# A change to a kernel

A Trainium2 kernel in raw Bass. Each change is traced through the code before it is run; then its result is given, and at the end why.

## The inputs

From the reference program:

~~~python
kernel_name = 'mk_xattn_ffn_d4_seqx_r8_81a8c9'
~~~

The reference program's inputs, by name, type and shape:

~~~text
x: float32 [8, 128, 512]
ctx_4096: float32 [8, 128, 512]
itok_BxS2_0_2047: int32 [8, 128]
mask_1x1xSxS2_ff0: float32 [1, 1, 128, 128]
L0_xattn_Wq: float32 [512, 512]
L0_xattn_Wk: float32 [512, 128]
L0_xattn_Wv: float32 [512, 128]
L0_xattn_Wo: float32 [512, 512]
L0_ffn_gate_t: int32 [1792, 512]
L0_ffn_up_t: int32 [1792, 512]
L0_ffn_down_t: int32 [512, 1792]
L0_ffn_gate_s: float32 [1792]
L0_ffn_up_s: float32 [1792]
L0_ffn_down_s: float32 [512]
L1_xattn_Wq: float32 [512, 4096]
L1_xattn_Wk: float32 [512, 1024]
L1_xattn_Wv: float32 [512, 1024]
L1_xattn_Wo: float32 [4096, 512]
L1_xattn_q_norm_w: float32 [128]
L1_xattn_k_norm_w: float32 [128]
L1_ffn_router_w: float32 [8, 512]
L1_ffn_router_b: float32 [8]
L1_ffn_A: float32 [8, 16, 512]
L1_ffn_Bm: float32 [8, 512, 16]
L2_xattn_Wq: float32 [512, 512]
L2_xattn_Wk: float32 [512, 128]
L2_xattn_Wv: float32 [512, 128]
L2_xattn_Wo: float32 [512, 512]
L2_ffn_W_gate: float32 [512, 8]
L2_ffn_b_gate: float32 [8]
L2_ffn_W_e: float32 [8, 512, 512]
L2_ffn_b_e: float32 [8, 512]
L3_xattn_q_proj_w: float32 [4096, 512]
L3_xattn_k_proj_w: float32 [1024, 512]
L3_xattn_v_proj_w: float32 [1024, 512]
L3_xattn_o_proj_w: float32 [512, 4096]
L3_xattn_q_norm_w: float32 [128]
L3_xattn_k_norm_w: float32 [128]
L3_ffn_base_w: float32 [512, 512]
L3_ffn_base_b: float32 [512]
L3_ffn_A: float32 [64, 512]
L3_ffn_B: float32 [16, 512, 64]
L3_ffn_router_w: float32 [16, 512]
~~~

## The kernel

This version passes the check below. Parts that the changes do not touch are left out, as marked.

~~~python
from contextlib import ExitStack
import numpy as np
import concourse.bass as bass
from concourse import mybir
F32 = mybir.dt.float32
F16 = mybir.dt.float16
BF16 = mybir.dt.bfloat16
I32 = mybir.dt.int32
U32 = mybir.dt.uint32
ALU = mybir.AluOpType
ACT = mybir.ActivationFunctionType
AXX = mybir.AxisListType.X
P = 128
B = 8
S = 128
# ... lines 16 to 19 left out
HPG = 4
ND = 16
# ... lines 22 to 29 left out
UNSCALE = 1.0 / WSCALE
QKV = DC * (HPG * P) + DC * 2 * P
WOUT = HPG * D
MAX_SCALE = 64.0
# ... lines 34 to 42 left out
for _name, _n in (("ident", P), ("max_head", HPG), ("iota", 16), ("gate_s", FC), ("up_s", FC),
# ... lines 44 to 48 left out
def weight_items():
    items, qkv, out = [], 0, 0
    def a(name, i, n, scaled=True):
        nonlocal qkv
        items.append((name, i, n, "qkv", qkv, scaled))
        qkv += 1
    def o(name, i, n, scaled=True):
        nonlocal out
        items.append((name, i, n, "out", out, scaled))
# ... lines 58 to 87 left out
    return items
ITEMS = weight_items()
NUMBER = {(name, i): k for k, (name, i, *_rest) in enumerate(ITEMS)}
PIECES = 4
# ... lines 92 to 98 stand in the diff
def piece_of(k, p):
    w = ITEMS[k][2] // PIECES
    return slice(p * w, (p + 1) * w)
CTX_AT = {0: (1,), 3: (2,), 4: (3,), 6: (4, 5), 7: (6, 7)}
# ... lines 103 to 109 stand in the diff
def ffn0_pieces(v):
    j, q = divmod(v, 4)
    if j + 1 < FP:
        k = NUMBER["w_ffn0", j + 1]
# ... lines 114 to 147 left out
TILES, LATE = (2, 1), (0, 1)
# ... lines 149 to 157 left out
NARROW_LOADS = [{b: NUMBER[item] + 2 for item, b in t.items()} for t in (
# ... lines 159 to 173 left out
def build(nc, ins, out):
    ctx = ExitStack()
    with ctx:
        def sb(name, shape, dt):
            return ctx.enter_context(nc.sbuf_tensor(name, [P] + shape, dt))
        def sem(name):
            return ctx.enter_context(nc.semaphore(name))
# ... lines 181 to 225 left out
        ropek_a, ropek_b = sb("ropek_a", [P], F32), sb("ropek_b", [P], F32)
        posf = sb("posf", [B], F32)
        angle, turns, red = (sb(n, [B, 2, 8], F32) for n in ("angle", "turns", "red"))
# ... lines 229 to 235 stand in the diff
        max_parts = sb("max_parts", [4 * P], F16)
        max_slots = max_parts[:, :].rearrange("p (c s m j h t) -> p s j t m c h", s=4, m=2, j=2, h=HPG, t=2)[:, 3, 0]
        bd_flat = bd_lo[:, :, :].rearrange("p a b -> p (a b)")
# ... lines 239 to 244 left out
        def max_rows(b):
            return q_home[b % 3][96:128, :].rearrange("p (c h t) -> p h c t", c=4, h=HPG)
        q_parts = hid_flat[:, :].bitcast(F16)
        p16 = hid_flat[:, :].bitcast(F16)
        def p_part(part, h, tiles):
            at = part * tiles * HPG * S
            return p16[:, at:at + tiles * HPG * S].rearrange("p (j h t) -> p j h t", j=tiles, h=HPG)[:, :, h, :]
        def p_turned_slot(s, tiles):
            return 0 if tiles == 2 else s % 2 * 2 * HPG * S
        def p_turned_part(s, part, j, tiles):
            at = p_turned_slot(s, tiles) + (part * tiles + j) * HPG * S
            return pT_flat[:, at:at + HPG * S]
        k_parts = squares[:, 0:512].bitcast(F16)
        q_part_slots = q_parts.rearrange("p (c s m d) -> p s m c d", m=2, s=4, d=ND)
# ... lines 259 to 298 left out
        bank = [ctx.enter_context(nc.psum_tensor(f"bank{i}", [P, 512], F32)) for i in range(8)]
        Q, KV, S0, S1, PT0, PT1, O, Y = range(8)
# ... lines 301 to 304 left out
        def gate_unit(v):
            j, ch, hf = v // 4, v // 2 % 2, v % 2
# ... lines 307 to 309 left out
        def s_bank(b, g):
            return bank[(S0, KV, PT0, PT1)[g % 4] if b == 0 else (S0, KV if g < 4 else Q)[g % 2]]
        def o_bank(t):
            return bank[(S1, O, Y)[t % 3]]
        def halves16(q):
            return bank[q][:, :].bitcast(F16)
        def c(name):
            a, b = COLS[name]
            return const[:, a:b]
        ident = c("ident")
        def landed(k, p):
            src = raw[:, k % 2, 0:ITEMS[k][2]]
            if not ITEMS[k][5] and ITEMS[k][0] != "w_ffn0d":
                src = src.bitcast(I32)
            return src[:, piece_of(k, p)], WSCALE if ITEMS[k][5] else 1.0
# ... lines 325 to 327 left out
        x_loaded = [sem(f"x_loaded{i}") for i in range(4)]
        const_loaded, expert_b_loaded, pos_loaded, wgate2_loaded = (
            sem(n) for n in ("const_loaded", "expert_b_loaded", "pos_loaded", "wgate2_loaded"))
        ctx_loaded = [sem(f"ctx_loaded{i}") for i in range(4)]
        first_scaled, first_low = sem("first_scaled"), sem("first_low")
        raw_loaded = [sem(f"raw_loaded{i}") for i in range(2)]
        hi_split, split_done = sem("hi_split"), sem("split_done")
        ctx_hi_split, ctx_split, wgate2_split = sem("ctx_hi_split"), sem("ctx_split"), sem("wgate2_split")
        qkv_used, out_used = sem("qkv_used"), sem("out_used")
        w_comb_ready = sem("w_comb_ready")
        ln_stats = sem("ln_stats")
        ln_aggr, ln_est, ln_act, ln_newton, ln_shift, ln_norm, ln_T, ln_hi, ln_lo = (
            sem(n) for n in ("ln_aggr", "ln_est", "ln_act", "ln_newton", "ln_shift", "ln_norm", "ln_T", "ln_hi", "ln_lo"))
        (w_kvproj, w_qproj, w_sums, w_scores, w_attn, w_out) = (
            sem("w_" + n) for n in ("kvproj", "qproj", "sums", "scores", "attn", "outp"))
        w_sqlo = sem("w_sqlo")
        w_turned_hi, w_turned = sem("w_turned_hi"), sem("w_turned")
        w_kturned = [sem(f"w_kturned{i}") for i in range(2)]
        (w_exp, w_sqq, w_log, w_rms0, w_vhi, w_phi, w_qhi, w_khi, w_ohi) = (
            sem("w_" + n) for n in ("exp", "sqq", "log", "rms0", "vhi", "phi", "qhi", "khi", "ohi"))
        (w_masked, w_rowmax, w_max, w_inv, w_meank, w_meanq, w_newton, w_vlo, w_plo, w_qlo, w_klo, w_olo, w_y) = (
            sem("w_" + n) for n in ("masked", "rowmax", "max", "inv", "meank", "meanq", "newton", "vlo", "plo",
                                    "qlo", "klo", "olo", "y"))
        (nb_projq, nb_proj, nb_maxT, nb_oT, nb_out) = (
            sem("nb_" + n) for n in ("projq", "proj", "maxT", "oT", "outp"))
        nb_qturned, nb_kturned, nb_kzero = sem("nb_qturned"), sem("nb_kturned"), sem("nb_kzero")
        (ng_scores, ng_turned, ng_attn) = (sem("ng_" + n) for n in ("scores", "turned", "attn"))
        (nb_vhi, nb_qhi, nb_khi, nb_ohi, ng_exp) = (
            sem(n) for n in ("nb_vhi", "nb_qhi", "nb_khi", "nb_ohi", "ng_exp"))
        (nb_vlo, nb_rope_q, nb_rope_k, nb_qlo, nb_klo, nb_max_hi, nb_max_lo, nb_max_rows, nb_inv, nb_on, nb_olo,
# ... lines 358 to 363 stand in the diff
        angles, sines = sem("angles"), sem("sines")
        f0_gu, f0_y, f0_silu, f0_hid, f0_split, down_scaled, f0_add = (
            sem("f0_" + n) for n in ("gu", "y", "silu", "hid", "split", "down_scaled", "add"))
        f0_split_hi = sem("f0_split_hi")
        rt_z, rt_copy, rt_step, rt_exp, rt_done = (sem("rt_" + n) for n in ("z", "copy", "step", "exp", "done"))
        mx_mixed, mx_T, mx_hi, mx_lo, mx_y, mx_add, base_b_added = (
            sem("mx_" + n) for n in ("mixed", "T", "hi", "lo", "y", "add", "base_b_added"))
        e_y, e_tmp, e_relu, e_add = (sem("e_" + n) for n in ("y", "tmp", "relu", "add"))
        stored = sem("stored")
        block = ctx.enter_context(nc.Block())
        @block.sync
        def _(sp):
            sp.dma_start(pos[:, :], ins["pos"]).then_inc(pos_loaded, 16)
            def load_x(q):
                sp.dma_start(x[:, 2 * q:2 * q + 2, :], ins["x"][:, 2 * q:2 * q + 2, :]).then_inc(x_loaded[q], 16)
            def load_ctx(h):
                sp.dma_start(ctx_raw[h], ins["ctxT"][h]).then_inc(ctx_loaded[h], 16)
            load_x(0)
            sp.dma_start(raw[:, 0, :], ins["w_qkv0"][0]).then_inc(raw_loaded[0], 16)
            sp.dma_start(const[:, :], ins["const"]).then_inc(const_loaded, 16)
# ... lines 384 to 388 left out
            def load(k, name, i):
# ... lines 390 to 392 left out
                sp.dma_start(dst, ins[name][i]).then_inc(raw_loaded[k % 2], 16)
            def load_item(k):
                name, i = ITEMS[k][0:2]
                if k == 2:
                    sp.wait_ge(first_low, 1)
                if k >= 2:
                    sp.wait_ge(split_done, k - 1)
                load(k, name, i)
            def turn_probs(n, s):
                U = n * UNITS + s
                runs = HPG * TILES[n]
                if U:
                    sp.wait_ge(w_attn, U if n == 0 else max(U - 1, UNITS))
                at = p_turned_slot(s, TILES[n])
                sp.wait_ge(w_phi, U + 1)
                sp.dma_start_transpose(pT_flat[:, at:at + runs * S].rearrange("p (r t) -> p r t", r=runs),
                                       p16[:, 0:runs * S]).then_inc(w_turned_hi, 16)
                at += runs * S
                sp.wait_ge(w_plo, U + 1)
                sp.dma_start_transpose(pT_flat[:, at:at + runs * S].rearrange("p (r t) -> p r t", r=runs),
                                       p16[:, runs * S:2 * runs * S]).then_inc(w_turned, 16)
            def turn_narrow(n, b):
                BB = n * B + b
                if b == 0:
                    sp.wait_ge(n_consts, n + 1)
# ... lines 418 to 423 stand in the diff
            def narrow(n, last):
                for b in range(B):
                    turn_narrow(n, b)
                    if n == 0 and b == 2:
                        sp.wait_ge(ctx_split, B)
                        sp.dma_start(expert_b[:, :, :], ins["expert_b"]).then_inc(expert_b_loaded, 16)
# ... lines 430 to 433 left out
            def turn_keys(n, u):
                U = n * UNITS + u
                runs = 2 * TILES[n]
                sp.wait_ge(w_khi, U + 1)
                sp.wait_ge(w_klo, U + 1)
                if U >= 2:
                    sp.wait_ge(w_scores, U - 1)
                sp.dma_start_transpose(kT[:, u % 2, 0:runs * S].rearrange("p (r t) -> p r t", r=runs),
                                       k16[:, u % 2, 0:runs * P]).then_inc(w_kturned[u % 2], 16)
            for k in range(1, min(NARROW_LOADS[0].values())):
                load_item(k)
                if k == 2:
                    sp.dma_start(wgate2[:, :], ins["wgate2"]).then_inc(wgate2_loaded, 16)
# ... lines 447 to 463 left out
            for b in range(B):
                sp.wait_ge(mx_add, B + b + 1)
                sp.dma_start(out[:, b, :], x[:, b, :]).then_inc(stored, 16)
            sp.wait_ge(stored, 16 * B)
        @block.gpsimd
        def _(pool):
            def ones(n):
# ... lines 471 to 474 left out
                for m in range(2):
                    op = pool.memset(k_part_slots[:, 3, m], MAX_SCALE)
                op.then_inc(nb_kzero, 1)
            def zeros(n):
                if n:
                    pool.wait_ge(ln_T, (4 * n + 1) * B)
                for m in range(2):
                    op = pool.memset(q_part_slots[:, 3, m], 0.0)
                op.then_inc(n_consts, 1)
            def ctx_low(b):
                pool.wait_ge(ctx_hi_split, b + 1)
                pool.tensor_tensor(ctxT_lo[:, :, b * S:(b + 1) * S], expert_b[:, b, :].rearrange("p (c t) -> p c t", c=DC),
                                   ctxT_hi[:, :, b * S:(b + 1) * S], ALU.subtract).then_inc(ctx_split, 1)
            def roped_q(b):
                pool.wait_ge(nb_rope_q, b + 1)
# ... lines 490 to 497 left out
            def q_lo(b):
                pool.wait_ge(nb_qhi, b + 1)
                pool.tensor_tensor(q_part_slots[:, 1], qn[:, :].rearrange("p (m c d) -> p m c d", m=2, d=ND),
                                   q_part_slots[:, 0], ALU.subtract).then_inc(nb_qparts, 1)
            def k_lo(b):
# ... lines 503 to 508 stand in the diff
                if j >= 4:
                    pool.wait_ge(ng_attn, J - 3)
                p32, hi, lo = p_ring(j)
                pool.tensor_tensor(lo, p32, hi, ALU.subtract).then_inc(ng_plo, 1)
            def narrow(n, rope):
                if rope:
                    roped_q(0)
# ... lines 516 to 521 stand in the diff
                    if rope and b == -1 and g in CTX_AT:
                        for t in CTX_AT[g]:
                            ctx_low(t)
                    if j >= 0:
                        probs_lo(n, j)
                    if rope and g == 2 and p < B:
# ... lines 528 to 537 stand in the diff
            pool.wait_ge(raw_loaded[0], 16)
            src, scale = landed(0, 1)
            hi, lo = split_to(0, 1)
            scaled = rope_flat[:, 0:QKV // PIECES]
            pool.tensor_scalar(scaled, src, scale, 1.0, ALU.mult, ALU.mult).then_inc(first_scaled, 1)
            pool.wait_ge(first_scaled, 1)
            pool.wait_ge(hi_split, 2)
            pool.tensor_tensor(lo, scaled, hi, ALU.subtract).then_inc(first_low, 1)
            ctx_low(0)
            pool.wait_ge(const_loaded, 16)
            pool.tensor_copy(ident_16[:, :], ident)
# ... lines 549 to 553 left out
            pool.tensor_tensor(wgate2_lo[:, :], wgate2[:, :], wgate2_hi[:, :], ALU.subtract).then_inc(wgate2_split, 1)
# ... lines 555 to 562 left out
        def _(pe):
# ... lines 564 to 585 left out
            def turn_tile(n, b):
# ... lines 587 to 595 left out
                slot = ln_slot(n, b)
# ... lines 597 to 601 left out
            def narrow(n, name, filler):
# ... lines 603 to 607 left out
                def proj_q(b, chunks):
                    if chunks[0] == 0:
                        pe.wait_ge(ln_lo, 2 * n * 2 * B + b + 1)
                        if b:
                            pe.wait_ge(nb_rope_q if n == 0 else nb_qlo, b)
                        if b >= 3:
                            pe.wait_ge(ng_max, (n * B + b - 1) * G)
                    mm = passes(bank[Q][:, :], [(xnT_hi[:, k, tok(b)], xnT_lo[:, k, tok(b)], wqh[:, k, :], wql[:, k, :])
# ... lines 616 to 618 left out
                def proj_kv(b, chunks=(0, 1, 2, 3)):
                    if n == 0 and chunks[0] == 0:
                        pe.wait_ge(ctx_split, b + 1)
                    if b and chunks[0] == 0:
                        pe.wait_ge(ng_max, (n * B + b - 1) * G + (6 if b == 1 else 4))
                        pe.wait_ge(nb_vlo, n * B + b)
                        if n == 1:
                            pe.wait_ge(nb_klo, b)
                    mm = passes(bank[KV][:, 0:256], [(ctxT_hi[:, k, tok(b)], ctxT_lo[:, k, tok(b)], wkh[:, k, :],
                                                      wkl[:, k, :]) for k in chunks], start=chunks[0] == 0,
                                stop=chunks[-1] == 3)
                    if chunks[-1] == 3:
                        mm.then_inc(nb_proj, 1)
                    if b == B - 1 and chunks[-1] == 3:
                        pe.wait_ge(nb_proj, (n + 1) * B)
                        pe.sem_inc(qkv_used, 1)
                def scores(b, e):
                    BB = n * B + b
                    J = BB * G + e
                    if e == 0:
                        pe.wait_ge(nb_vlo, BB + 1)
                        pe.wait_ge(nb_qturned, 16 * (BB + 1))
                        pe.wait_ge(nb_kturned, 16 * (BB + 1))
                        if b:
                            pe.wait_ge(nb_max_rows, BB)
                            pe.wait_ge(nb_max_rows_act, BB)
                    if n == 1 and b == 0 and e == 2:
                        pe.wait_ge(ln_lo, 4 * n * B + 6)
                    if b == 0 and e >= 4:
                        pe.wait_ge(ng_max, J - 3)
                    elif b:
                        pe.wait_ge(ng_max, J - 1)
                    if 1 <= b < B - 1 and e == 5:
                        pe.wait_ge(nb_rope_q if n == 0 else nb_qlo, b + 2)
                    ch, two = divmod(e, 2)
                    for i in range(2):
                        at = (ch * HPG + 2 * two + i) * P
                        mm = pe.matmul(s_bank(b, e)[:, i * 256:(i + 1) * 256], qst(b)[:, at:at + P],
                                       kst(b)[:, ch].rearrange("p m t -> p (m t)"), start=True, stop=True)
# ... lines 658 to 669 stand in the diff
                    if g == 0:
                        pe.wait_ge(nb_max_rows, n * B + b + 1)
                        pe.wait_ge(nb_max_rows_act, n * B + b + 1)
                    if j >= 2:
                        pe.wait_ge(ng_exp, n * UNITS + j - 1)
                    m, ch = divmod(g, 4)
                    pe.matmul(bank[PT0 + j % 2][:, :], kst(b)[:, ch, m, :], qst(b)[:, ch * 512:(ch + 1) * 512],
                              start=True, stop=True).then_inc(ng_turned, 1)
                def attend(j):
# ... lines 679 to 681 left out
                    if g == 0:
# ... lines 683 to 686 left out
                        if b >= 2:
                            pe.wait_ge(nb_y, BB - 1)
# ... lines 689 to 692 left out
                    for h in range(HPG):
                        at = (g % 4 * HPG + h) * (ND + 1)
                        mm = passes(o_bank(2 * b + g // 4)[:, at:at + ND + 1],
# ... lines 696 to 717 left out
                def early(b):
# ... lines 719 to 722 left out
                    if b == 5 and n == 1:
                        proj_kv(0)
                if n == 0:
# ... lines 726 to 730 left out
                    proj_kv(0)
                else:
                    normed(4, early)
                for j in range(-G, UNITS + 4):
                    b, g = divmod(j, G)
                    f, p = b + 1, b + 2
                    if 0 <= j < UNITS:
# ... lines 738 to 744 stand in the diff
                        proj_q(p, PROJ_Q_AT[g])
                    if n == 0 and b == -1 and g in (1, 3, 4):
                        for t in {1: (2, 3), 3: (4, 5), 4: (6, 7)}[g]:
                            turn_tile(0, t)
# ... lines 749 to 758 stand in the diff
                        out_proj(b - 1, OUT_PROJ_AT[g])
                    if b == B - 1 and g >= 3:
                        turn_tile(4 * n + 1, g - 3)
                    if b == B and g < 3:
# ... lines 763 to 765 left out
            def gate_up(v, parts=(0, 1)):
                j, ch, hf = gate_unit(v)
                slot = ITEMS[NUMBER["w_ffn0", j]][4] % 2
# ... lines 769 to 772 left out
                for part in parts:
                    a = part * 1024 + ch * 512
                    mm = passes(bank[2 * (v % 2) + part][:, :],
                                [(wa_hi[:, slot, a + k * P:a + (k + 1) * P], wa_lo[:, slot, a + k * P:a + (k + 1) * P],
# ... lines 777 to 789 left out
            def ffn0():
                def down_proj(j, b):
                    slot = ITEMS[NUMBER["w_ffn0d", j]][4] % 2
# ... lines 793 to 815 left out
                pe.wait_ge(nb_y, B)
# ... lines 817 to 847 left out
            def wide(n, ln, name, tiles):
                par_a, par_o = ITEMS[NUMBER["w_qkv" + name, 0]][4] % 2, ITEMS[NUMBER["w_out" + name, 0]][4] % 2
                width = tiles * S
                def scores(U, s):
                    pe.wait_ge(w_kturned[s % 2], 16 * (U // 2 + 1))
                    if s >= 1:
                        pe.wait_ge(w_exp, U)
                    half, b = s // 4 % 2, s % 4
                    for h in range(HPG):
                        bk, at = divmod(h * width, 512)
                        q = slice(h * 512 + b * S, h * 512 + (b + 1) * S)
                        mm = passes(bank[S0 + bk][:, at:at + width],
                                    [(qh_hi[:, half, q], qh_lo[:, half, q], kT[:, s % 2, 0:width], kT[:, s % 2, width:2 * width])])
                    mm.then_inc(w_scores, 1)
# ... lines 862 to 1001 left out
            def turn_mixed(n, b, chunks):
# ... lines 1003 to 1005 left out
                for k in range(chunks):
                    at = bank[b % 2 if n == 0 else k // 4]
                    mm = pe.transpose(at[:, k % 4 * P:(k % 4 + 1) * P], mixed[:, b % 2, k * P:(k + 1) * P], ident)
                mm.then_inc(mx_T, 1)
            def ffn1():
                slot = ITEMS[NUMBER["w_ffn1", 0]][4] % 2
# ... lines 1012 to 1027 left out
            def expert(r):
                e, b = ffn2_tile(r)
                slot = ITEMS[NUMBER["w_ffn2", e]][4] % 2
# ... lines 1031 to 1084 left out
            def ffn3():
                slot = ITEMS[NUMBER["w_ffn3a", 0]][4] % 2
# ... lines 1087 to 1136 left out
        def _(act):
            def high(k, p):
                name, index, n, kind, slot, scaled = ITEMS[k]
                if p == 0:
# ... lines 1141 to 1144 left out
                    if slot >= 2:
                        act.wait_ge(qkv_used if kind == "qkv" else out_used, slot - 1)
                src, scale = landed(k, p)
                act.activation(split_to(k, p)[0], src, ACT.Copy, scale=scale).then_inc(hi_split, 1)
            def inverse_roots(n, g):
# ... lines 1150 to 1153 left out
                act.activation(ln_r0[:, lo:hi], ln_log[:, lo:hi], ACT.Exp, scale=-0.5).then_inc(ln_act, 1)
            def tile_high(n, b):
                act.wait_ge(ln_T, n * B + b + 1)
                act.activation(xnT_hi[:, :, b * S:(b + 1) * S],
                               ln_bank(n, b)[:, :].rearrange("p (c t) -> p c t", c=DC), ACT.Copy).then_inc(ln_hi, 1)
            def flow_norm(n, g):
                lo, hi = LN_GROUPS[n][g]
                act.wait_ge(ln_shift, flow_link(n, g) + 1)
                for b in range(lo, hi):
                    if b >= 4:
                        act.wait_ge(ln_T, n * B + b - 3)
                    act.activation(flow_slot[b % 4], x[:, b, :], ACT.Identity, bias=ln_b[:, b:b + 1],
                                   scale=ln_r[:, b:b + 1]).then_inc(ln_norm, 1)
# ... lines 1167 to 1172 left out
            def ctx_high(b):
                act.wait_ge(ctx_loaded[b // 2], 16)
                act.activation(ctxT_hi[:, :, b * S:(b + 1) * S], expert_b[:, b, :].rearrange("p (c t) -> p c t", c=DC),
                               ACT.Copy).then_inc(ctx_hi_split, 1)
            def narrow(n, rope):
                def q_part(b):
                    BB = n * B + b
                    if b:
                        act.wait_ge(nb_qturned, 16 * BB)
                    if rope:
                        act.wait_ge(nb_qn, b + 1)
                        src, scale = qn[:, :], 1.0
# ... lines 1185 to 1191 stand in the diff
                def k_part(b):
                    BB = n * B + b
                    if b:
                        act.wait_ge(nb_kturned, 16 * BB)
                    else:
                        act.wait_ge(nb_kzero, n + 1)
                    if rope:
                        act.wait_ge(nb_kn, b + 1)
                        src, scale = kn[:, 0:P], 1.0
                    else:
                        src, scale = bank[KV][:, 0:P], UNSCALE
                    for slot in (0, 1):
                        op = act.activation(k_part_slots[:, slot], src.rearrange("p (m c d) -> p m c d", m=2, d=ND), ACT.Copy,
                                            scale=scale)
                    op.then_inc(nb_khi, 1)
                def v_part(b):
                    BB = n * B + b
                    act.wait_ge(nb_proj, BB + 1)
                    if rope:
                        act.wait_ge(nb_rope_k, b + 1)
                    if b >= 4:
                        act.wait_ge(ng_attn, (BB - 3) * G)
                    act.activation(vn_hi[:, b % 4, :, 0:ND], bank[KV][:, P:2 * P].rearrange("p (g d) -> p g d", d=ND), ACT.Copy,
# ... lines 1215 to 1224 stand in the diff
                    if J == 0:
                        act.wait_ge(ln_T, B)
                    if j >= 4:
# ... lines 1228 to 1232 left out
                def out_hi(b):
# ... lines 1234 to 1236 left out
                    act.activation(oT_hi[:, :], o_bank(2 * b + 1)[:, :], ACT.Copy).then_inc(nb_ohi, 1)
                q_part(0)
                v_part(0)
                k_part(0)
# ... lines 1241 to 1243 left out
                for j in range(-G, UNITS + 4):
                    b, g = divmod(j, G)
                    f, p = b + 1, b + 2
                    if n == 0 and b == -1:
# ... lines 1248 to 1262 left out
                        if g == 5:
                            tile_high(0, 6)
                            tile_high(0, 7)
                            for t in range(4, B):
# ... lines 1267 to 1279 stand in the diff
                        q_part(p)
                    ln = 4 * n + 1
                    if b == B - 1:
# ... lines 1283 to 1292 left out
                    for k, pc in narrow_pieces(n, j):
                        high(k, pc)
# ... lines 1295 to 1300 left out
            def gate(v):
                j, ch, hf = gate_unit(v)
# ... lines 1303 to 1305 left out
                cc = 2 * j + ch
                act.activation(silu[:, v % 2, :], bank[2 * (v % 2)][:, :], ACT.Silu,
                               scale=c("gate_s")[:, cc:cc + 1]).then_inc(f0_silu, 1)
# ... lines 1309 to 1318 left out
            def wide(n, tiles):
                width = tiles * S
                nr = 4 + tiles
                def queries(p):
# ... lines 1323 to 1325 left out
                    act.activation(squares[:, 0:512], q_bank(p)[:, :], ACT.Square, scale=UNSCALE)
                    act.activation(sq_hi, q_bank(p)[:, :], ACT.Square, scale=UNSCALE).then_inc(w_sqq, 1)
                    act.activation(qh_hi[:, p // 4 % 2, p % 4 * 512:(p % 4 + 1) * 512], q_bank(p)[:, :], ACT.Copy,
                                   scale=w_comb[:, n:n + 1]).then_inc(w_qhi, 1)
                def root(chain, lo, hi):
                    act.activation(rms_log[:, lo:hi], rms_a[:, lo:hi], ACT.Ln).then_inc(w_log, 1)
                    act.wait_ge(w_log, n * CHAINS + chain)
                    act.activation(rms_r0[:, lo:hi], rms_log[:, lo:hi], ACT.Exp, scale=-0.5).then_inc(w_rms0, 1)
# ... lines 1334 to 1336 left out
                def keys_hi(u, chain):
# ... lines 1338 to 1341 left out
                    for j in range(tiles):
                        op = act.activation(k16[:, u % 2, j * P:(j + 1) * P], kv_bank(u)[:, 2 * j * P:(2 * j + 1) * P], ACT.Copy,
                                            scale=rms_r[:, (u - 2) % 8, 4 + j:5 + j])
                    op.then_inc(w_khi, 1)
                def keys_of(u):
# ... lines 1347 to 1350 left out
                    act.activation(v_hi[:, u % 4, 0:width].rearrange("p (j s) -> p j s", j=tiles), kv[:, :, P:2 * P],
                                   ACT.Copy, scale=UNSCALE).then_inc(w_vhi, 1)
# ... lines 1353 to 1384 left out
                def step(s):
# ... lines 1386 to 1389 left out
                    def soft():
                        if s < UNITS:
# ... lines 1392 to 1394 left out
                            for h in range(HPG):
                                bk, at = divmod(h * width, 512)
                                if tiles == 2:
                                    src, scale = bank[S0 + bk][:, at:at + width], rms_r[:, ring + h, s % 4:s % 4 + 1]
                                else:
                                    src, scale = masked[:, h * S:(h + 1) * S], 1.0
# ... lines 1401 to 1462 left out
            def router(n, E, low, soft):
                if n == 2:
                    for q in range(2):
                        act.wait_ge(rt_done, B + q + 2)
                        act.activation(down[:, 4 * q:4 * q + 4, 0:low], quad(q)[:, :, E:E + low], ACT.Copy,
                                       scale=0.5 * UNSCALE).then_inc(rt_copy, 1)
# ... lines 1469 to 1475 left out
            def mix(n, chunks):
                for b in range(B):
# ... lines 1478 to 1480 left out
                    for k in range(0, chunks, 4):
                        w = min(4, chunks - k) * P
                        src = bank[b % 2 if n == 0 else k // 4]
# ... lines 1484 to 1532 left out
        def _(dve):
            def low(k, p):
                dve.wait_ge(hi_split, PIECES * k + p + 1)
                src, scale = landed(k, p)
# ... lines 1537 to 1540 left out
            def scale_down(j):
                k = NUMBER["w_ffn0d", j]
                dve.wait_ge(raw_loaded[k % 2], 16 * (k // 2 + 1))
                src = raw[:, k % 2, 0:1024].rearrange("p (c n) -> p c n", c=2)
# ... lines 1545 to 1552 left out
            def tile_stats(b, written, count):
                dve.wait_ge(written, count)
                dve.bn_stats(stats[:, b, :], x[:, b, :]).then_inc(ln_stats, 1)
# ... lines 1556 to 1574 left out
            def norm_tile(n, b):
# ... lines 1576 to 1580 left out
                slot = ln_slot(n, b)
# ... lines 1582 to 1587 left out
            def low_part(n, b):
                dve.wait_ge(ln_hi, n * B + b + 1)
                dve.tensor_tensor(xnT_lo[:, :, b * S:(b + 1) * S], ln_bank(n, b)[:, :].rearrange("p (c t) -> p c t", c=DC),
                                  xnT_hi[:, :, b * S:(b + 1) * S], ALU.subtract).then_inc(ln_lo, 1)
# ... lines 1592 to 1638 left out
            def narrow(n, rope):
                def heads(ap, h):
                    return ap.rearrange("p (h d) -> p h d", h=h)
                def q_part(b):
                    BB = n * B + b
                    if rope:
                        cs, sn = cosw[:, b, :].unsqueeze(1), sinw[:, b, :].unsqueeze(1)
                        dve.wait_ge(nb_projq, BB + 1)
                        if b:
                            dve.wait_ge(nb_qn, b)
                        products(heads(bank[Q][:, :], 32), heads(rope_a, 32), heads(rope_b, 32), cs, sn, 32, nb_rope_q)
                    else:
                        dve.wait_ge(nb_qhi, BB + 1)
                        for m in range(2):
                            op = dve.scalar_tensor_tensor(q_part_slots[:, 1, m], heads(bank[Q][:, m * 256:(m + 1) * 256], 16),
                                                          0.25 * UNSCALE, q_part_slots[:, 0, m], ALU.mult, ALU.subtract)
                        op.then_inc(nb_qlo, 1)
# ... lines 1656 to 1667 left out
                def kv_low(b):
                    BB = n * B + b
                    dve.wait_ge(nb_vhi, BB + 1)
                    if not rope:
                        dve.wait_ge(nb_khi, BB + 1)
                    dve.scalar_tensor_tensor(vn_lo[:, b % 4, :, 0:ND], heads(bank[KV][:, P:2 * P], G), UNSCALE,
                                             vn_hi[:, b % 4, :, 0:ND], ALU.mult, ALU.subtract).then_inc(nb_vlo, 1)
                    if not rope:
                        for m in range(2):
                            op = dve.scalar_tensor_tensor(k_part_slots[:, 2, m], heads(bank[KV][:, m * 64:(m + 1) * 64], 4), UNSCALE,
                                                          k_part_slots[:, 0, m], ALU.mult, ALU.subtract)
                        op.then_inc(nb_klo, 1)
# ... lines 1680 to 1709 stand in the diff
                    BB = n * B + b
                    t = 2 * BB + half
                    dve.wait_ge(ng_attn, BB * G + 4 * half + 4)
# ... lines 1713 to 1719 left out
                def out_lo(b):
                    dve.wait_ge(nb_ohi, n * B + b + 1)
                    dve.tensor_tensor(oT_lo[:, :], o_bank(2 * b + 1)[:, :], oT_hi[:, :], ALU.subtract).then_inc(nb_olo, 1)
                def add(b):
                    BB = n * B + b
# ... lines 1725 to 1731 stand in the diff
                if n == 0:
                    tile_stats(3, x_loaded[1], 16)
                    variances(0, 1)
                    tile_stats(4, x_loaded[2], 16)
                    tile_stats(5, x_loaded[2], 16)
                    variances(0, 2)
                    flow_roots(0, 1)
                kv_low(0)
                for j in range(-G, UNITS + 5):
                    b, g = divmod(j, G)
                    f, p = b + 1, b + 2
                    if n == 0 and b == -1 and g == 0:
                        tile_stats(6, x_loaded[3], 16)
                        tile_stats(7, x_loaded[3], 16)
                        variances(0, 3)
                        flow_roots(0, 2)
                    if g == 0 and b >= 2:
# ... lines 1749 to 1761 stand in the diff
                        if g in (2, 3, 4):
                            low_part(0, 2 * g - 2)
# ... lines 1764 to 1778 stand in the diff
                        if g == 0:
                            variances(ln, 0)
                        if g == 1:
# ... lines 1782 to 1798 left out
                    if b == B and g == 3:
                        low_part(ln, 6)
                        if n == 0:
# ... lines 1802 to 1808 stand in the diff
                norm_tile(ln, 7)
                low_part(ln, 7)
            def hidden(v):
                j, ch, hf = gate_unit(v)
                cc = 2 * j + ch
# ... lines 1814 to 1824 left out
                dve.tensor_copy(hid_hi[:, j % 2, ch, where], hid[:, v % 2, :]).then_inc(f0_split_hi, 1)
                dve.wait_ge(f0_split_hi, v + 1)
                dve.tensor_tensor(hid_lo[:, j % 2, ch, where], hid[:, v % 2, :], hid_hi[:, j % 2, ch, where],
                                  ALU.subtract).then_inc(f0_split, 1)
            def ffn0():
# ... lines 1830 to 1836 left out
                def finish(b):
                    r = (FP - 1) * B + b
                    add(r)
                    tile_stats(b, f0_add, down_link(r) + 1)
# ... lines 1841 to 1872 left out
            def wide(n, tiles, eps):
# ... lines 1874 to 1880 left out
                def values_low(s):
                    kv = kv_bank(s)[:, 0:tiles * 256].rearrange("p (j s) -> p j s", j=tiles)
                    v = (s + 2) % 4
                    dve.scalar_tensor_tensor(v_lo[:, v, 0:width].rearrange("p (j s) -> p j s", j=tiles),
                                             kv[:, :, P:2 * P], UNSCALE,
                                             v_hi[:, v, 0:width].rearrange("p (j s) -> p j s", j=tiles),
                                             ALU.mult, ALU.subtract).then_inc(w_vlo, 1)
                def queries(p):
                    dve.wait_ge(w_sqq, n * UNITS + p + 1)
                    dve.tensor_tensor(sq_lo, squares[:, 0:512], sq_hi, ALU.subtract).then_inc(w_sqlo, 1)
                    dve.wait_ge(w_qhi, n * UNITS + p + 1)
                    piece = slice(p % 4 * 512, (p % 4 + 1) * 512)
                    dve.scalar_tensor_tensor(qh_lo[:, p // 4 % 2, piece], q_bank(p)[:, :], w_comb[:, n:n + 1],
                                             qh_hi[:, p // 4 % 2, piece], ALU.mult, ALU.subtract).then_inc(w_qlo, 1)
# ... lines 1895 to 2104 left out
            def mix(n, E, R, scale):
# ... lines 2106 to 2118 left out
                def mixed_low(b):
                    dve.wait_ge(mx_hi, n * B + b + 1)
                    hi, lo = mixT(n, b)
                    for k in range(0, chunks, 4):
                        w = min(4, chunks - k) * P
                        src = bank[b % 2 if n == 0 else k // 4]
# ... lines 2125 to 2281 left out
~~~

## The check

Each version is built for the chip and then run in the instruction-level simulator with its race detector on. The run must end, and the outputs must be finite and agree with the reference within bounds. A version can fail by a data race, a semaphore race, a deadlock, NaN or inf, wrong values, a read of memory that it has not written, or a refusal by the build. The simulator fills memory that was never written with NaN and refuses most reads of bytes that still belong to an earlier tile.

## Change 1, to the kernel above

~~~diff
--- before.py
+++ after.py
@@ -92,7 +92,8 @@
 SCORES_AT = {2: (0, 1), 3: (2, 3), 4: (4, 5), 5: (6,), 6: (7,)}
 FIRST_SCORES_AT = {2: (0, 1), 3: (2, 3), 4: (4, 5), 5: (6, 7)}
 PROJ_Q_AT = {0: (0,), 1: (1, 2, 3)}
-PROJ_KV_AT = {5: (0,), 6: (1, 2, 3)}
+PROJ_KV_AT = {4: (0,), 5: (1,), 6: (2, 3)}
+FIRST_KV_AT = {5: (0,), 6: (1, 2, 3)}
 OUT_PROJ_AT = {6: (0,), 7: (1, 2, 3)}
 def scores_at(f, g):
     return (SCORES_AT if f else FIRST_SCORES_AT).get(g, ())
@@ -103,7 +104,7 @@
 def narrow_pieces(n, j):
     items = ((NUMBER["w_out0", 0], NUMBER["w_ffn0", 0]) if n == 0 else
              (NUMBER["w_out2", 0], NUMBER["w_ffn2", 0]))
-    for k, at in zip(items, ((-3, -2, -1, 0), (23, 24, 31, 32)) if n == 0 else ((-3, -2, 0, 1), (22, 25, 26, 29))):
+    for k, at in zip(items, ((-3, -2, 5, 6), (21, 22, 29, 30))):
         if j in at:
             return [(k, at.index(j))]
     return []
@@ -229,7 +230,7 @@
         trig = sb("trig", [B, 2, 8], F32)
         cosw, sinw = sb("cosw", [B, ND], F32), sb("sinw", [B, ND], F32)
         inv_total_n = sb("inv_total_n", [2, 16], F32)
-        negmax_n = sb("negmax_n", [32], F32)
+        negmax_n, max_scaled = sb("negmax_n", [32], F32), sb("max_scaled", [32], F32)
         hid = sb("hid", [2, D], F32)
         hid_flat = hid[:, :, :].rearrange("p a b -> p (a b)")
         ident_16 = sb("ident_16", [P], F16)
@@ -358,6 +359,7 @@
          nb_y, ng_max) = (
             sem(n) for n in ("nb_vlo", "nb_rope_q", "nb_rope_k", "nb_qlo", "nb_klo", "nb_max_hi", "nb_max_lo",
                              "nb_max_rows", "nb_inv", "nb_on", "nb_olo", "nb_y", "ng_max"))
+        nb_qcopy = sem("nb_qcopy")
         nb_max_rows_act, k_zero = sem("nb_max_rows_act"), sem("k_zero")
         n_consts, nb_qn, nb_kn, nb_qparts, nb_kparts, ng_plo = (
             sem(n) for n in ("n_consts", "nb_qn", "nb_kn", "nb_qparts", "nb_kparts", "ng_plo"))
@@ -418,6 +420,8 @@
                 if b >= 3:
                     sp.wait_ge(ng_turned, (BB - 2) * G)
                 sp.wait_ge(nb_qparts if n == 0 else nb_qlo, b + 1)
+                if n == 1:
+                    sp.wait_ge(nb_qcopy, b + 1)
                 sp.dma_start_transpose(qst(b).rearrange("p (r t) -> p r t", t=S), q_parts[:, :]).then_inc(nb_qturned, 16)
                 sp.wait_ge(nb_kparts if n == 0 else nb_klo, b + 1)
                 sp.dma_start_transpose(k_home[b % 3].rearrange("p (r t) -> p r t", t=S), k_parts[:, :]).then_inc(nb_kturned, 16)
@@ -503,6 +507,14 @@
                 pool.wait_ge(nb_khi, b + 1)
                 pool.tensor_tensor(k_part_slots[:, 2], kn[:, 0:P].rearrange("p (m c d) -> p m c d", m=2, d=ND),
                                    k_part_slots[:, 0], ALU.subtract).then_inc(nb_kparts, 1)
+            def max_lo(n, b):
+                BB = n * B + b
+                pool.wait_ge(nb_max_hi, BB + 1)
+                src = max_scaled[:, :].rearrange("p (m c h) -> p m c h", m=2, c=4)
+                pool.tensor_tensor(max_slots[:, 1], src, max_slots[:, 0], ALU.subtract).then_inc(nb_max_lo, 1)
+            def q_copy(b):
+                pool.wait_ge(nb_qhi, B + b + 1)
+                pool.tensor_copy(q_part_slots[:, 2], q_part_slots[:, 0]).then_inc(nb_qcopy, 1)
             def probs_lo(n, j):
                 J = n * UNITS + j
                 pool.wait_ge(ng_exp, J + 1)
@@ -516,6 +528,8 @@
                     roped_k(0)
                     q_lo(0)
                     k_lo(0)
+                else:
+                    q_copy(0)
                 for j in range(-G, UNITS):
                     b, g = divmod(j, G)
                     f, p = b + 1, b + 2
@@ -528,10 +542,14 @@
                         roped_q(p)
                     if rope and g == 4 and p < B:
                         q_lo(p)
+                    if g == 5 and f < B:
+                        max_lo(n, f)
                     if rope and g == 5 and p < B:
                         roped_k(p)
                     if rope and g == 7 and p < B:
                         k_lo(p)
+                    if not rope and g == 2 and p < B:
+                        q_copy(p)
             ones(0)
             zeros(0)
             pool.memset(max_parts[:, :], 0.0)
@@ -658,12 +676,9 @@
                     mm.then_inc(ng_scores, 1)
                 def turn_max(b):
                     pe.wait_ge(nb_max_lo, n * B + b + 1)
-                    if b == 0:
-                        pe.wait_ge(nb_rope_q if n == 0 else nb_qlo, 2)
-                    for to in (S0, Q):
-                        for ch in range(4):
-                            mm = pe.transpose(halves16(to)[:, ch * P:(ch + 1) * P], max_parts[:, ch * P:(ch + 1) * P],
-                                              ident_16[:, :])
+                    for ch in range(4):
+                        mm = pe.transpose(halves16(S0)[:, ch * P:(ch + 1) * P], max_parts[:, ch * P:(ch + 1) * P],
+                                          ident_16[:, :])
                     mm.then_inc(nb_maxT, 1)
                 def turned_scores(j):
                     b, g = divmod(j, G)
@@ -738,7 +753,8 @@
                         turned_scores(j)
                     if f < B:
                         for e in scores_at(f, g)[:1]:
-                            scores(f, e)
+                            if not (f and e == 0):
+                                scores(f, e)
                     if 2 <= j <= UNITS + 1:
                         attend(j - 2)
                     if g in PROJ_Q_AT and p < B:
@@ -749,10 +765,13 @@
                     if f < B:
                         for e in scores_at(f, g)[1:]:
                             scores(f, e)
-                    if g == (2 if b < B else 2) and b >= 1:
+                    if g == 1 and 1 <= f < B:
+                        scores(f, 0)
+                    if g == 2 and b >= 1:
                         out_T(b - 1)
-                    if g in PROJ_KV_AT and p < B:
-                        proj_kv(p, PROJ_KV_AT[g])
+                    kv_at = PROJ_KV_AT if p > 1 else FIRST_KV_AT
+                    if g in kv_at and p < B:
+                        proj_kv(p, kv_at[g])
                     if g == 7 and f < B:
                         turn_max(f)
                     if g in OUT_PROJ_AT and 1 <= b < B:
@@ -1185,7 +1204,7 @@
                     else:
                         act.wait_ge(nb_projq, BB + 1)
                         src, scale = bank[Q][:, :], 0.25 * UNSCALE
-                    for slot in (0, 2):
+                    for slot in (0, 2) if rope else (0,):
                         op = act.activation(q_part_slots[:, slot], src.rearrange("p (m c d) -> p m c d", m=2, d=ND), ACT.Copy,
                                             scale=scale)
                     op.then_inc(nb_qhi, 1)
@@ -1215,10 +1234,9 @@
                                    scale=UNSCALE).then_inc(nb_vhi, 1)
                 def spread_max(b):
                     act.wait_ge(nb_maxT, n * B + b + 1)
-                    src = halves16(Q)[96:128, 0:512].rearrange("p (c t) -> p c t", c=4)
-                    for h in (2, 3):
-                        op = act.activation(max_rows(b)[:, h], src, ACT.Copy, scale=c("max_head")[96:128, h:h + 1])
-                    op.then_inc(nb_max_rows_act, 1)
+                    src = halves16(S0)[96:128, 0:512].rearrange("p (c t) -> p c t", c=4)
+                    act.activation(max_rows(b)[:, 3], src, ACT.Copy,
+                                   scale=c("max_head")[96:128, 3:4]).then_inc(nb_max_rows_act, 1)
                 def soft(j):
                     J = n * UNITS + j
                     act.wait_ge(ng_turned, J + 1)
@@ -1267,13 +1285,16 @@
                                 ctx_high(t)
                     if not rope and g == 2 and p < B:
                         q_part(p)
+                    if g == 7 and p < B:
+                        v_part(p)
+                        if not rope:
+                            k_part(p)
                     if 0 <= j < UNITS:
                         soft(j)
+                    if rope and g == 7 and p < B:
+                        k_part(p)
                     if g == 7 and f < B:
                         spread_max(f)
-                    if g == 7 and p < B:
-                        v_part(p)
-                        k_part(p)
                     if g == (4 if b < B else 3) and b >= 1:
                         out_hi(b - 1)
                     if rope and g == 4 and p < B:
@@ -1680,30 +1701,25 @@
                 def row_max(b, g):
                     BB = n * B + b
                     dve.wait_ge(ng_scores, BB * G + g + 1)
-                    if g == 0 and BB:
-                        dve.wait_ge(nb_max_lo, BB)
                     ch, two = divmod(g, 2)
                     at = ch * HPG + 2 * two
                     dve.tensor_reduce(negmax_n[:, :].rearrange("p (m h) -> p h m", m=2)[:, at:at + 2, :],
                                       s_bank(b, g)[:, :].rearrange("p (i m t) -> p i m t", i=2, m=2), AXX, ALU.max,
                                       negate=True).then_inc(ng_max, 1)
-                def max_halves(b):
+                def max_hi(b):
                     BB = n * B + b
                     dve.wait_ge(ng_max, (BB + 1) * G)
                     if BB:
                         dve.wait_ge(nb_maxT, BB)
+                        dve.wait_ge(nb_max_lo, BB)
                     src = negmax_n[:, :].rearrange("p (m c h) -> p m c h", m=2, c=4)
-                    dve.tensor_scalar(max_slots[:, 0], src, 1 / MAX_SCALE, None, ALU.mult).then_inc(nb_max_hi, 1)
-                    dve.wait_ge(nb_max_hi, BB + 1)
-                    for m in range(2):
-                        op = dve.scalar_tensor_tensor(max_slots[:, 1, m], src[:, m], 1 / MAX_SCALE, max_slots[:, 0, m],
-                                                      ALU.mult, ALU.subtract)
-                    op.then_inc(nb_max_lo, 1)
+                    dve.tensor_scalar(max_slots[:, 0], src, 1 / MAX_SCALE, None, ALU.mult)
+                    dve.tensor_scalar(max_scaled[:, :], negmax_n[:, :], 1 / MAX_SCALE, None, ALU.mult).then_inc(nb_max_hi, 1)
                 def spread_max(b):
                     BB = n * B + b
                     dve.wait_ge(nb_maxT, BB + 1)
                     src = halves16(S0)[96:128, 0:512].rearrange("p (c t) -> p c t", c=4)
-                    for h in (0, 1):
+                    for h in (0, 1, 2):
                         op = dve.tensor_scalar(max_rows(b)[:, h], src, c("max_head")[96:128, h:h + 1], None, ALU.mult)
                     op.then_inc(nb_max_rows, 1)
                 def normalise(b, half):
@@ -1725,7 +1741,8 @@
                     dve.wait_ge(nb_out, BB + 1)
                     dve.scalar_tensor_tensor(x[:, b, :], o_bank(2 * b + 1)[:, :], UNSCALE, x[:, b, :], ALU.mult,
                                              ALU.add).then_inc(nb_y, 1)
-                    tile_stats(b, nb_y, BB + 1)
+                    if b >= 4:
+                        tile_stats(b, nb_y, BB + 1)
                 q_part(0)
                 if rope:
                     k_rope(0)
@@ -1749,13 +1766,13 @@
                         add(b - 2)
                     if g == 1 and b >= 1:
                         normalise(b - 1, 1)
-                    if not rope and g == 3 and p < B:
-                        q_part(p)
                     if f < B:
                         for e in scores_at(f, g):
                             row_max(f, e)
                             if e == G - 1:
-                                max_halves(f)
+                                max_hi(f)
+                    if not rope and g == 3 and p < B:
+                        q_part(p)
                     if n == 0 and b == -1:
                         if g == 1:
                             flow_roots(0, 3)
@@ -1764,15 +1781,19 @@
                             low_part(0, 2 * g - 1)
                     if rope and g == 1 and p < B:
                         q_part(p)
-                    if g == (4 if b < B else 3) and b >= 1:
+                    if g == (5 if b < B - 1 else 4 if b < B else 3) and b >= 1:
                         out_lo(b - 1)
                     if rope and g == 6 and p < B:
                         k_rope(p)
                     if g == 7 and 0 <= b < B:
                         normalise(b, 0)
+                    if g == 7 and 2 <= b < 6:
+                        tile_stats(b - 2, nb_y, n * B + b - 1)
+                    if not rope and g == 6 and p < B:
+                        kv_low(p)
                     if g == 6 and f < B:
                         spread_max(f)
-                    if g == 6 and p < B:
+                    if rope and g == 6 and p < B:
                         kv_low(p)
                     ln = 4 * n + 1
                     if b == B - 1:
@@ -1802,7 +1823,7 @@
                             hidden(0)
                     if g == 4 and b == B:
                         add(b - 1)
-                    for k, pc in narrow_pieces(n, j - 1):
+                    for k, pc in narrow_pieces(n, j - 2):
                         low(k, pc)
                 variances(ln, 3)
                 roots(ln, 3)
~~~

### Trace

1. The hunks in order:
- PROJ_KV_AT starts at g=4, and FIRST_KV_AT keeps the old slots for p=1 (bank KV).
- narrow_pieces moves the split steps, and the DVE lag becomes j-2 (raw, hi_split, split_done).
- max_scaled [32] F32 and semaphore nb_qcopy are new; sp waits on nb_qcopy for n=1.
- Pool gains max_lo (max_slots[:, 1]) and q_copy (q_part_slots[:, 2]).
- turn_max writes only bank S0, once, and its b==0 wait is gone.
- PE issues scores(f, 0) at g=1 for f>=1.
- ACT q_part writes only slot 0 for n=1.
- ACT spread_max reads S0 instead of Q and keeps only head 3.
- ACT v_part and k_part move within g=7.
- DVE row_max loses a wait. max_halves becomes max_hi, and spread_max takes heads 0, 1 and 2.
- tile_stats for tiles 0 to 3, q_part, out_lo and kv_low move.

2. PROJ_KV_AT. For p=2 (b=0), proj_kv starts at g=4. It waits for `ng_max, (n * B + b - 1) * G + 4`, which is 12 for n=0, so e=0..3 of tile 1 are reduced. For tile 1, s_bank uses KV only at e=1 and e=3, and both are covered. Waits on nb_vlo (and nb_klo for n=1) cover the DVE reads of the previous tile. Tile 0 uses KV at e=1 and e=5. Its successor p=1 keeps g=5 and waits for 6 maxima. DVE reduces e=3 at g=3, before anything that needs the new projection. This place closes.

3. narrow_pieces. The first item is now split at j=-3, -2, 5, 6, and DVE finishes it at loop step 8 (b=1, g=0). The second ends at 30, so DVE finishes it at step 32. load_item waits for `split_done, k - 1`, so a load placed too early on sp could hold back turn_narrow. A load after turn_narrow(1) is released at step 8, while scores(2, 0) needs the next turn only at step 9. A load after turn_narrow(4) is released at 32, before step 33. The table of load positions is left out, so nothing printed shows a cycle.

4. max_scaled and max_hi. DVE writes max_slots[:, 0], then max_scaled, and increments nb_max_hi on the later instruction. Pool's max_lo waits for `nb_max_hi, BB + 1` and reads both. Could tile 1 overwrite max_scaled while Pool still reads tile 0? max_hi waits for `nb_max_lo, BB`, which is 1 for BB=1, so it cannot. Slot 1 is safe as well: DVE has waited for nb_maxT BB before it raises nb_max_hi. The wait removed from row_max guarded negmax_n; the next tile's row_max still stands behind DVE's wait for nb_maxT in spread_max, which PE raises behind nb_max_lo and so behind nb_max_hi. The ScalarE/VectorE queues are strict FIFO by the Trainium skill page on PSUM, so nb_max_hi on the later instruction covers the earlier one's read of negmax_n too. The operands of max_lo are all in SBUF with matching [m, c, h] shapes of 2, 4, 4, which is legal on Pool. Scaling by 1/64 is exact.

5. Can Pool block at max_lo? At b=0, g=5 it has done probs_lo(5). PE at step 6 attends j=4, whose low part is ready, and issues scores(1, 7). DVE reduces it and raises nb_max_hi, and Pool proceeds. PE reaches turn_max(1) at step 7. At b=-1, FIRST_SCORES_AT puts e=7 at g=5, which is also reachable. No cycle follows.

6. q_copy. For n=1 ACT writes slot 0 and raises nb_qhi. Pool waits for `B + b + 1` and copies into slot 2, and sp waits for `nb_qcopy, b + 1`: 1 for b=0, 8 for b=7. q_copy(0), q_copy(1) at b=-1 and q_copy(2..7) give 8 increments. ACT had waited for nb_qturned before writing slot 0, so the old transpose has finished reading slot 2. Closed.

7. scores(f, 0) at g=1. For f=1, n=0 it writes S0 and waits for nb_max_rows 1, nb_max_rows_act 1 and ng_max 7. The last S0 scores of tile 0 are e=4. For later f they are e=6, which is count J-1. Both spreads of the old tile are finished. The q and k parts it needs come from the preceding block, so the earlier issue is not circular.

8. Moves at g=7 and statistics. For n=1, DVE kv_low(p) waits for ACT v_part and k_part, which now come before soft, and spread_max follows on both queues. For n=0, v_part needs k_rope at DVE g=6, ahead of DVE's spread_max. tile_stats(0) runs at b=2 with nb_y >= n*B+1, which is exactly tile 0's add; b=5 gives tile 3. Tiles 4 to 7 stay in add. All are covered.

9. turn_max and the two spreads. `for to in (S0, Q)` is gone, and four transposes write halves16(S0), 1 KiB of the 2 KiB bank. Dropping the nb_rope_q/nb_qlo wait is harmless, because it guarded only Q. The last transpose raises nb_maxT.
DVE then does `dve.wait_ge(nb_maxT, BB + 1)` and reads `halves16(S0)[96:128, 0:512]` for heads 0, 1 and 2. ACT does `act.wait_ge(nb_maxT, n * B + b + 1)` and reads `halves16(S0)[96:128, 0:512]` for head 3.
Both wait for 1 at tile 0. DVE raises nb_max_rows afterwards and ACT raises nb_max_rows_act afterwards; neither engine waits for the other's semaphore in the printed spreads. Is there a path through something else? For tile 0, ACT handles `soft(j)` only for j>=0, and at j=-1 it runs v_part(1), k_part(1) and then its spread. These end before the ACT read and do not wait for the DVE spread. DVE kv_low(1) comes after DVE's spread for rope, but ACT does not wait for it, so nothing there orders ACT behind the spread.

10. Is a shared read harmless? The Trainium skill's "PSUM — Partial Sum Buffer" says that two engines on one bank and 32-partition quadrant at once collide, reads against reads included, and that ScalarE with VectorE reads raise PSUM_COLLISION and mostly return wrong data. Partitions 96:128 are one quadrant, and S0 is one bank. Formerly ACT read bank Q and DVE read S0. The kernel separates such pairs elsewhere: ACT's v_part waits for nb_rope_k, although DVE's key rope and ACT's value copy take different columns of KV. Disjoint write targets, heads 0..2 against head 3, do not remove the conflict on the source.

11. The finding recurs for every tile of both narrow stages, first at tile 0 of n=0. No deadlock, unwritten operand or count error appears in the printed lines. The hidden load positions stay a lesser doubt. The forecast is a reported PSUM bank conflict between the ACT and DVE spread_max reads of S0, before any value comparison matters.

Verdict before the run: it fails with a data race (chance of passing: 17 in 100).

### Result

The version failed with a data race.

~~~text
PsumBankConflict: PSUM bank conflict (core 0): Activation READ(bank2) and the earlier DVE READ(bank2) both use PSUM bank 2, partitions 96-127, and nothing orders them: the earlier instruction is DVE instruction #104 and engine Activation is only synchronized with DVE instructions through #101.
Prior Instruction I-25211 : DVE TensorScalarPtr out=[dt.float16@bd_hi_set+393472:[[4096, 32], [512, 4], [1, 128]]] in=[dt.float16@bank2_set+98304:[[1024, 32], [1, 512]], dt.float32@const_set+129538:[[1348, 32], [1, 1]]] op0=AluOpType.mult reverse0=False op1=AluOpType.bypass reverse1=False apply_transpose=False is_tensor_scalar_addr=False is_scalar_tensor_tensor=False is_tensor_tensor_scan=False negate_second_output=False  update:S[nb_max_rows]++1
Current Instruction I-18779 : ACT Activation wait:S[nb_maxT]>=1 out=[dt.float16@bd_hi_set+393600:[[4096, 32], [512, 4], [1, 128]]] in=[dt.float16@bank2_set+98304:[[1024, 32], [1, 512]], 0, dt.float32@const_set+129539:[[1348, 32], [1, 1]], 0] func=ActivationFunctionType.Copy  update:S[nb_max_rows_act]++1
~~~

## Trying a fix

Step 9 found it and step 10 gave the rule. I-25211, DVE #104, is the head 2 read raising nb_max_rows; I-18779 is ACT's head 3 read on bank 2, partitions 96-127, waiting only for nb_maxT>=1. ACT must also wait for tile b's nb_max_rows.

~~~diff
--- before.py
+++ after.py
@@ -1235,4 +1235,5 @@
                 def spread_max(b):
                     act.wait_ge(nb_maxT, n * B + b + 1)
+                    act.wait_ge(nb_max_rows, n * B + b + 1)
                     src = halves16(S0)[96:128, 0:512].rearrange("p (c t) -> p c t", c=4)
                     act.activation(max_rows(b)[:, 3], src, ACT.Copy,
~~~

The increment sits on DVE's last spread read, so ACT reads S0 only afterwards, for every tile of both stages. PE already waits for both spreads before it reuses S0. Before its spread DVE needs ACT's v_part and, for n=1, k_part, but both precede ACT's new wait, so no cycle appears. The unseen load positions remain a risk: the first item now finishes splitting at step 8, which could stall a turn that scores(1, 0) needs. Chance of passing: 77 in 100.

The patched version passed the check.

The pass confirms that ordering ACT's read behind DVE's removes the conflict, and meets no deadlock under the left-out load table; the patched version was not run on a chip. It cures the fault and gives up the overlap of the head 3 copy with DVE's reads. "ACT must also wait" is too strong: DVE waiting or a second bank would do. "DVE needs ACT's v_part" is false for n=0: there `kv_low(p)` follows the spread.

## Why change 1 failed

The rule that decides the case is in the message and in the skill page on PSUM: accesses of two engines to one bank and 32-partition quadrant have to be ordered, reads included. Before the change `for to in (S0, Q)` gave each engine a bank of its own.

A chip would be harmed whenever the reads overlap: the page reports `PSUM_COLLISION` and mostly wrong data for a ScalarE read with a VectorE read. This kernel on a chip: not run.

The trace in hindsight. The forecast before the first run was right, decided by steps 9 and 10. Step 6 is too broad in one clause: ACT's `nb_qturned` wait stands under `if b:`, so it does not cover `q_part(0)` of the second stage. There the wait for `nb_projq, BB + 1` does the work, because PE waited for `nb_qturned` 128 at `scores(7, 0)` of the first stage, before it projects the second. The message shows tile 0 of the first stage; the recurrence that step 11 claims follows from the code and was not seen in a run.

Step 3 left the load positions open because that table is left out. Step 9's claim about ACT at j=-1 also leaned on `roped_k`, whose body is left out; the message settles that nothing orders the two reads. The patched version keeps the load schedule, `max_scaled`, `q_copy` and the moved work, so its pass settles those doubts for the simulator only.

To carry over. When a change merges two PSUM copies into one, list the engines that read the remaining bank and check that something orders each pair within a 32-partition quadrant, even if both only read.
